# A change to a kernel

A Trainium2 kernel in raw Bass. Each change is traced through the code before it is run; then its result is given, and at the end why.

## The inputs

From the reference program:

~~~python
kernel_name = 'mk_decoder_preln_d1_seqx_r4_e64f81'
~~~

The reference program's inputs, by name, type and shape:

~~~text
x: float32 [8, 256, 512]
ctx_2048: float32 [8, 256, 512]
L0_attn_Wq: float32 [512, 512]
L0_attn_Wk: float32 [512, 128]
L0_attn_Wv: float32 [512, 128]
L0_attn_Wo: float32 [512, 512]
L0_xattn_ssm_kernel: float32 [32, 512]
L0_xattn_D: float32 [32]
L0_ffn_w_gate: float32 [2048, 512]
L0_ffn_w_up: float32 [2048, 512]
L0_ffn_w_down: float32 [512, 2048]
L0_ffn_subln_weight: float32 [2048]
~~~

## The kernel

This version passes the check below. Parts that the changes do not touch are left out, as marked.

~~~python
from contextlib import ExitStack
import concourse.bass as bass
from concourse import mybir
ALU = mybir.AluOpType
ACT = mybir.ActivationFunctionType
AX = mybir.AxisListType
BF16 = mybir.dt.bfloat16
F32 = mybir.dt.float32
F32R = mybir.dt.float32r
I32 = mybir.dt.int32
P = 128
B, T, C = 8, 256, 512
TT = T // P
CK = C // P
HKV, G, DH = 4, 4, 32
HQ = HKV * G
NV = TT * HKV
H2, HD = 32, 8
# ... lines 19 to 34 stand in the diff
    def at(self, turn, n):
        return turn * self.per + n
def wait(eng, signal, turn, n):
    eng.wait_ge(signal.sem, signal.at(turn, n))
def apart(eng):
    eng.nop(nofuse=True)
def spread(ap, n):
    return ap[:, :, None].broadcast_to([ap.shape[0], ap.shape[1], n])
def attention(nc, ctx, m, x, ctxt, wq, wv, wo, ssm, dskip, wall, krows):
    def sb(name, shape, dt=F32):
        return ctx.enter_context(nc.sbuf_tensor(name, shape, dt))
    def sig(name, per=1):
        return Signal(ctx.enter_context(nc.semaphore(name)), per)
    NH = NV + TT * HQ
    wq_s, wv_s, wo_s = sb("wq_s", [P, CK, C]), sb("wv_s", [P, CK, P]), sb("wo_s", [P, CK, C])
# ... lines 50 to 53 left out
    xn, xt = sb("xn", [P, TT, C]), sb("xt", [P, CK, T])
    xn2 = sb("xn2", [P, TT, C])
# ... lines 56 to 58 left out
    qn, vn = sb("qn", [P, TT, C]), sb("vn", [P, TT, P])
    qpart = [m.kv[r].rearrange("p l n -> p (l n)")[:, 0:G * T] for r in range(2)]
    qx = sb("qx", [P, HKV, G * T])
    kparts = sb("kparts", [P, NV, 2, 2, DH])
    kx = sb("kx", [P, HKV, T])
    vo = sb("vo", [P, TT, P])
    pt = m.big.rearrange("p (s k n) -> p s k n", s=TT, k=HKV)
    yt = sb("yt", [P, G, T])
    osq = sb("osq", [P, C])
    half = sb("half", [P, TT])
# ... lines 69 to 78 stand in the diff
    s_xt, s_xte, s_q, s_v = sig("s_xt", 2), sig("s_xte", 2), sig("s_q", 2), sig("s_v")
    s_sq, s_vn, s_khi, s_klo = sig("s_sq", 3), sig("s_vn"), sig("s_khi"), sig("s_klo")
    s_ssq, s_ve2, s_nr, s_qn, s_ks = sig("s_ssq", 2), sig("s_ve2"), sig("s_nr", 11), sig("s_qn", 2), sig("s_ks")
    s_qt, s_qhi, s_qlo, s_kt, s_kx = sig("s_qt", 2), sig("s_qhi", 2), sig("s_qlo", 2), sig("s_kt", 2), sig("s_kx", 2)
    s_sc, s_e, s_vo, s_den, s_pv = sig("s_sc", 16), sig("s_e", 16), sig("s_vo"), sig("s_den", 2), sig("s_pv", 2)
    s_rd, s_y, s_wo = sig("s_rd", 2), sig("s_y", 2), sig("s_wo", 2)
    s_sso, s_ve3, s_ro, s_x1 = sig("s_sso", 2), sig("s_ve3"), sig("s_ro"), sig("s_x1", 2)
    s_bn2, s_mv2, s_ve4, s_rs4, s_xn2 = sig("s_bn2", 2), sig("s_mv2", 2), sig("s_ve4"), sig("s_rs4"), sig("s_xn2", 2)
    s_q2t, s_q2e = sig("s_q2t", 2), sig("s_q2e", 2)
    d_ws = [sig("d_ws0"), sig("d_ws1")]
    s_abs = sig("s_abs", 2)
    c_sum, c_tot, c_mean, c_scale = (sig(n) for n in ("c_sum", "c_tot", "c_mean", "c_scale"))
    def score(n):
        return n // 4, n // 2 % 2, n % 2
    block = ctx.enter_context(nc.Block())
    @block.sync
    def _(sp):
        def spread_q(i):
            wait(sp, s_qhi, i, 2)
            wait(sp, s_qlo, i, 2)
            for kv in range(HKV):
                for row in range(4):
                    sp.dma_start(qx[row * DH:(row + 1) * DH, kv, :], qpart[row % 2][kv * DH:(kv + 1) * DH, :]
                                 ).then_inc(d_qx[kv].sem, 16)
# ... lines 103 to 111 left out
        sp.dma_start(kp[:, P - 1:P - 1 + L], ssm).then_inc(d_k.sem, 16)
        sp.dma_start(dk[:], dskip.rearrange("(h o) -> h o", o=1)).then_inc(d_k.sem, 16)
# ... lines 114 to 116 left out
        sp.dma_start(krows[:, :], kp[:]).then_inc(d_kp.sem, 16)
        for r in range(2):
            sp.dma_start(wst[:, r, :], wall[r]).then_inc(d_ws[r].sem, 16)
        spread_q(1)
        with sp.Fori(2, B - 1) as i:
            spread_q(i)
            for r in range(2):
                wait(sp, s_abs, i - 2, r + 1)
                sp.dma_start(wst[:, r, :], wall[bass.ds((i - 1) * 2 + r, 1)].rearrange("o p n -> (o p) n")
                             ).then_inc(d_ws[r].sem, 16)
        spread_q(B - 1)
# ... lines 128 to 136 stand in the diff
            wait(pe, s_xn, i, t + 1)
            for k in range(CK):
                mm = pe.transpose(TB[:, t, k * P:(k + 1) * P], xn[:, t, k * P:(k + 1) * P], m.ident[:])
            mm.then_inc(s_xt.sem, 1)
        def v(i, t):
            wait(pe, s_xte, i, t + 1)
            for k in range(CK):
                mm = pe.matmul(TB[:, 0, t * P:(t + 1) * P], xt[:, k, t * P:(t + 1) * P], wv_s[:, k, :],
                               start=(k == 0), stop=(k == CK - 1))
            if t == TT - 1:
                mm.then_inc(s_v.sem, 1)
        def q(i, t, k, bank=MB):
            mm = pe.matmul(bank[:, t, :], xt[:, k, t * P:(t + 1) * P], wq_s[:, k, :],
                           start=(k == 0), stop=(k == CK - 1))
            if k == CK - 1:
                mm.then_inc(s_q.sem, 1)
        def qk_transpose(i, after=True):
            wait(pe, s_klo, i, 1)
            for t in range(TT):
# ... lines 156 to 158 left out
                for k in range(CK):
                    mm = pe.transpose(TB[:, t, k * P:(k + 1) * P], qn[:, t, k * P:(k + 1) * P], m.ident[:])
                mm.then_inc(s_qt.sem, 1)
            for kv in range(HKV):
                for t in range(TT):
                    mm = pe.transpose(MB[:, kv // 2, (kv % 2 * TT + t) * P:(kv % 2 * TT + t + 1) * P],
                                      kparts[:, t * HKV + kv, :, :, :].rearrange("p a b d -> p (a b d)"), m.ident[:])
                if kv % 2 == 1:
                    mm.then_inc(s_kt.sem, 1)
        def scores(i, n):
            kv, s, gp = score(n)
            if n % 4 == 0:
                wait(pe, d_qx[kv], i, 4 * 16)
# ... lines 172 to 175 left out
            pe.matmul(SB[:, n % 2, :], kx[:, kv, s * P:(s + 1) * P].bitcast(F32R),
                      qx[:, kv, gp * C:(gp + 1) * C].bitcast(F32R), start=True, stop=True).then_inc(s_sc.sem, 1)
        def q2_transpose(i, t, has_next=True):
# ... lines 179 to 181 left out
            for k in range(CK):
                mm = pe.transpose(TB[:, t, k * P:(k + 1) * P], xn2[:, t, k * P:(k + 1) * P], m.ident[:])
            mm.then_inc(s_q2t.sem, 1)
        def sum_weights(i):
            for gp in range(2):
                for s in range(TT):
                    for kv in range(HKV):
                        if s == 0 and kv == 0:
                            wait(pe, s_e, i, 15 + gp)
                        mm = pe.matmul(SB[kv * DH:(kv + 1) * DH, gp, :], m.ones[:, 0:DH],
                                       pt[:, s, kv, gp * C:(gp + 1) * C], start=(s == 0), stop=(s == TT - 1))
                mm.then_inc(s_den.sem, 1)
        def sum_values(i):
            wait(pe, s_vo, i, 1)
            for gp in range(2):
                for s in range(TT):
                    for kv in range(HKV):
                        mm = pe.matmul(OB[kv * DH:(kv + 1) * DH, gp, :], vo[:, s, kv * DH:(kv + 1) * DH],
                                       pt[:, s, kv, gp * C:(gp + 1) * C], start=(s == 0), stop=(s == TT - 1))
                mm.then_inc(s_pv.sem, 1)
        def project(i, first):
            if first:
                pe.wait_ge(d_wo.sem, 16)
            for t in range(TT):
                for k in range(CK):
                    if t == 0 and k % 2 == 0:
                        wait(pe, s_y, i, k // 2 + 1)
                    mm = pe.matmul(OB[:, t, :], yt[:, k, t * P:(t + 1) * P], wo_s[:, k, :],
                                   start=(k == 0), stop=(k == CK - 1))
                mm.then_inc(s_wo.sem, 1)
# ... lines 212 to 257 left out
        qk_transpose(0, after=False)
# ... lines 259 to 264 left out
        with pe.Fori(1, B - 2) as i:
            turn(i)
        turn(B - 2)
        turn(B - 1, has_next=False)
        pe.wait_ge(m.d_toep[0].sem, 16)
        pe.wait_ge(m.s_kv.sem, 1)
        pe.wait_ge(c_mean.sem, 1)
        convolutions(pe, m, 0).then_inc(m.s_conv.sem, 1)
        for t in range(TT):
            wait(pe, s_q2e, B - 2, t + 1)
            q2_transpose(B - 1, t, has_next=False)
    @block.scalar
    def _(act):
        def x_out(i, t):
            wait(act, s_xt, i, t + 1)
            act.copy(xt[:, :, t * P:(t + 1) * P], TB[:, t, :].rearrange("p (k t) -> p k t", k=CK)
                     ).then_inc(s_xte.sem, 1)
        def v_out(i, first=False):
            v = TB[:, 0, 0:TT * P]
            wait(act, s_v, i, 1)
            act.activation(sq[:, 0:TT * P], v, ACT.Square).then_inc(s_sq.sem, 1)
            act.copy(kparts[:, :, 0, :, :].bitcast(F32R),
                     v.rearrange("p (n d) -> p n d", d=DH)[:, :, None, :].broadcast_to([P, NV, 2, DH])
                     ).then_inc(s_khi.sem, 1)
            if not first:
                wait(act, s_vo, i - 1, 1)
            act.copy(vn.rearrange("p t n -> p (t n)"), v).then_inc(s_vn.sem, 1)
        def q_square(i, t, bank=MB):
            wait(act, s_q, i, t + 1)
            act.activation(sq[:, TT * P + t * C:TT * P + (t + 1) * C], bank[:, t, :], ACT.Square
                           ).then_inc(s_sq.sem, 1)
        def qk_out(i):
            for t in range(TT):
                wait(act, s_qt, i, t + 1)
                act.copy(qpart[0].rearrange("p (g t) -> p g t", g=G)[:, :, t * P:(t + 1) * P].bitcast(F32R),
                         TB[:, t, :].rearrange("p (k t) -> p k t", k=CK)).then_inc(s_qhi.sem, 1)
            for h in range(2):
                wait(act, s_kt, i, h + 1)
                act.copy(kx[:, 2 * h:2 * h + 2, :].rearrange("p k t -> p (k t)").bitcast(F32R), MB[:, h, :]
                         ).then_inc(s_kx.sem, 1)
        def exponential(i, n):
            kv, s, gp = score(n)
# ... lines 307 to 309 left out
            c = s * HKV + kv
            act.activation(pt[:, s, kv, gp * C:(gp + 1) * C], SB[:, n % 2, :],
                           ACT.Exp, scale=kscale[:, c:c + 1]).then_inc(s_e.sem, 1)
        def q2_out(i, t):
            wait(act, s_q2t, i, t + 1)
            act.copy(m.qo.rearrange("p l b n -> p l (b n)")[:, :, bass.ds(i * T + t * P, P)],
                     TB[:, t, :].rearrange("p (k t) -> p k t", k=CK)).then_inc(s_q2e.sem, 1)
        def project(i, has_prev):
            for t in range(TT):
# ... lines 319 to 323 left out
                act.activation(osq[:], OB[:, t, :], ACT.Square, accum_out=sso[:, t:t + 1]
                               ).then_inc(s_sso.sem, 1)
        def weight_sums(i):
            for r in range(2):
                act.wait_ge(d_ws[r].sem, i * 16)
                act.activation(wst[:, r, :], wst[:, r, :], ACT.Abs,
                               accum_out=m.wabs[:, bass.ds((i - 1) * 2 + r, 1)]).then_inc(s_abs.sem, 1)
# ... lines 331 to 361 left out
        v_out(0, first=True)
# ... lines 363 to 372 left out
        with act.Fori(1, B - 2) as i:
            turn(i)
        turn(B - 2)
        turn(B - 1, has_next=False)
        for t in range(TT):
            q2_out(B - 1, t)
    @block.vector
    def _(dve):
        def row(i, t):
            return m.x[:, bass.ds(t * B + i, 1), :].rearrange("p o c -> p (o c)")
# ... lines 383 to 392 left out
        def rows_in(i, first=False):
            layer_norm_stats(i, stats, mv, ve1, s_bn1, s_mv1, s_ve1)
            wait(dve, s_rs1, i, 1)
            for t in range(TT):
                if not first:
                    wait(dve, s_xt, i - 1, t + 1)
                nc.vector.tensor_scalar(xn[:, t, :], row(i, t), mv[:, t, 0:1], rs1[:, t:t + 1],
                                        ALU.subtract, ALU.mult).then_inc(s_xn.sem, 1)
        def k_low(i):
            wait(dve, s_khi, i, 1)
            wait(dve, s_vn, i, 1)
            nc.vector.tensor_tensor(kparts[:, :, 1, :, :].bitcast(F32R),
                                    TB[:, 0, 0:TT * P].rearrange("p (n d) -> p n d", d=DH)[:, :, None, :]
                                    .broadcast_to([P, NV, 2, DH]),
                                    kparts[:, :, 0, :, :], ALU.subtract).then_inc(s_klo.sem, 1)
        def qk_norms(i):
            for part, (lo, hi) in enumerate(((0, NV + HQ), (NV + HQ, NH))):
                wait(dve, s_sq, i, part + 2)
# ... lines 411 to 413 left out
            nc.vector.tensor_scalar(ve2[:], ssq[:], 1.0 / DH, RMS_EPS, ALU.mult, ALU.add).then_inc(s_ve2.sem, 1)
# ... lines 415 to 418 left out
            nc.vector.tensor_scalar(rqk[:].bitcast(I32), nt[:].bitcast(I32), -1.0, RSQRT_GUESS, ALU.mult, ALU.add
                                    ).then_inc(s_nr.sem, 1)
            for k in range(3):
                wait(dve, s_nr, i, 3 * k + 2)
                nc.vector.tensor_tensor(nt[:], rqk[:], rqk[:], ALU.mult).then_inc(s_nr.sem, 1)
                wait(dve, s_nr, i, 3 * k + 3)
                nc.vector.scalar_tensor_tensor(nt[:], nt[:], -0.5, ve2[:], ALU.mult, ALU.mult).then_inc(s_nr.sem, 1)
                wait(dve, s_nr, i, 3 * k + 4)
                nc.vector.scalar_tensor_tensor(rqk[:], nt[:], 1.5, rqk[:], ALU.add, ALU.mult).then_inc(s_nr.sem, 1)
        def q_normalise(i, bank=MB):
            wait(dve, s_nr, i, 11)
            for t in range(TT):
                nc.vector.tensor_tensor(qn[:, t, :].rearrange("p (h d) -> p h d", d=DH),
                                        bank[:, t, :].rearrange("p (h d) -> p h d", d=DH),
                                        spread(rqk[:, NV + t * HQ:NV + (t + 1) * HQ], DH), ALU.mult
                                        ).then_inc(s_qn.sem, 1)
        def k_scales(i, first=False):
            if not first:
                wait(dve, s_e, i - 1, 16)
            nc.vector.tensor_scalar(kscale[:], rqk[:, 0:NV], 1.0, None, ALU.mult).then_inc(s_ks.sem, 1)
# ... lines 439 to 446 left out
        def invert_sums(i, gp):
            wait(dve, s_den, i, gp + 1)
            nc.vector.reciprocal(y[:, gp * C:(gp + 1) * C], SB[:, gp, :]).then_inc(s_rd.sem, 1)
        def outputs(i, gp):
            wait(dve, s_pv, i, gp + 1)
            wait(dve, s_rd, i, gp + 1)
            nc.vector.tensor_tensor(y[:, gp * C:(gp + 1) * C], OB[:, gp, :], y[:, gp * C:(gp + 1) * C], ALU.mult
                                    ).then_inc(s_y.sem, 1)
        def residual(i):
            wait(dve, s_sso, i, 2)
            nc.vector.tensor_scalar(ve3[:], sso[:], 1.0 / C, RMS_EPS, ALU.mult, ALU.add).then_inc(s_ve3.sem, 1)
            wait(dve, s_ro, i, 1)
            for t in range(TT):
                nc.vector.scalar_tensor_tensor(row(i, t), OB[:, t, :], ro[:, t:t + 1], row(i, t),
                                               ALU.mult, ALU.add).then_inc(s_x1.sem, 1)
# ... lines 462 to 464 left out
            for t in range(TT):
                nc.vector.tensor_scalar(xn2[:, t, :], row(i, t), mv2[:, t, 0:1], rs4[:, t:t + 1],
                                        ALU.subtract, ALU.mult).then_inc(s_xn2.sem, 1)
        def weight_sums():
            dve.wait_ge(s_abs.sem, WCH)
            nc.vector.tensor_reduce(wsum[:], m.wabs.rearrange("p (w k) -> p w k", w=3), AX.X, ALU.add
                                    ).then_inc(c_sum.sem, 1)
        def weight_means():
            dve.wait_ge(c_tot.sem, 1)
            nc.vector.tensor_scalar(m.wmean[:], MB[:, 0, 0:3], 1.0 / (FF * C), Q_EPS, ALU.mult, ALU.max
# ... lines 475 to 478 left out
            nc.vector.tensor_copy(m.wscale.rearrange("p (w k) -> p w k", w=3), spread(wrec[:], WCH // 3))
# ... lines 480 to 509 left out
        rows_in(0, first=True)
# ... lines 511 to 515 left out
        k_scales(0, first=True)
        q_low(0)
        dve.wait_ge(d_x.sem, TT * 16)
        dve.wait_ge(d_k.sem, 32)
        nc.vector.tensor_tensor(kp[:, P - 1:P], kp[:, P - 1:P], dk[:], ALU.add).then_inc(c_kp.sem, 1)
        turn(0, has_prev=False)
        with dve.Fori(1, B - 2) as i:
            turn(i)
        turn(B - 2, rows=False)
        turn(B - 1, has_next=False)
    @block.gpsimd
    def _(pool):
# ... lines 528 to 530 left out
        def values(i, first=False):
            wait(pool, s_vn, i, 1)
            if not first:
                wait(pool, s_pv, i - 1, 2)
# ... lines 535 to 542 left out
            power(rs4, ve4, s_ve4, s_rs4, i)
        nc.gpsimd.memset(m.ident[:], 0.0).then_inc(c_ident.sem, 1)
        pool.wait_ge(c_ident.sem, 1)
        nc.gpsimd.affine_select(out=m.ident[:], in_=m.ident[:], compare_op=ALU.not_equal, fill=1.0, base=0,
                                pattern=[[-1, P]], channel_multiplier=1).then_inc(c_ident.sem, 1)
        pool.wait_ge(c_half.sem, 1)
        power(rs1, ve1, s_ve1, s_rs1, 0)
        values(0, first=True)
        power(rs1, ve1, s_ve1, s_rs1, 1)
        turn(0)
# ... lines 553 to 582 stand in the diff
        return Signal(ctx.enter_context(nc.semaphore(name)), per)
    NB = LB * B
# ... lines 585 to 664 stand in the diff
            act.activation(wst[:, r, :], wst[:, r, :], ACT.Identity, bias=m.magic[:, 0:1],
                           scale=m.wscale[:, bass.ds(n, 1)]).then_inc(s_rnd.sem, 1)
            act.wait_ge(s_rnd.sem, 2 * n + r + 1)
            apart(act)
            act.activation(m.wt[:, bass.ds(n, 1), r * HALF:(r + 1) * HALF].rearrange("p o n -> p (o n)"),
                           wst[:, r, :], ACT.Sign, bias=m.magic[:, 1:2]).then_inc(s_tern.sem, 1)
        def load_next(n, r):
# ... lines 672 to 690 stand in the diff
        add_up(dve, 0, 0)
        with dve.Fori(1, PR - 1) as i:
            for r in range(2):
                dve.wait_ge(s_red.sem, 2 * i + r - 1)
                multiply(dve, 2 * i + r, r)
                add_up(dve, 2 * i + r - 1, 1 - r)
    return sync, tensor, scalar, vector, gpsimd, multiply, add_up
def ffn(nc, ctx, m, g, out, multiply, add_up):
    def sb(name, shape, dt=F32):
        return ctx.enter_context(nc.sbuf_tensor(name, shape, dt))
    def two(name, shape, dt=F32):
        return [sb(f"{name}{r}", shape, dt) for r in range(2)]
    def sig(name, per=1):
        return Signal(ctx.enter_context(nc.semaphore("f_" + name)), per)
    IC = FF // C
    FK = FF // P
    gate_w, up_w = m.wt[:, 0:4, :], m.wt[:, 4:8, :]
# ... lines 708 to 715 stand in the diff
    conv_part = sb("conv_part", [P, LB, P])
    st, mv, ve, rs = sb("st", [P, 6]), sb("mv3", [P, 2]), sb("ve", [P, 1]), sb("rs", [P, 1])
    xn, xq32, xq = sb("xn3", [P, C]), sb("xq32", [P, C]), two("xq", [P, C], BF16)
    mx, cl, rc, s127, cx, cx2 = (sb(n, [P, 1]) for n in ("mx", "cl", "rc", "s127", "cx", "cx2"))
    cf_all = sb("cf_all", [P, NT])
    xqt = two("xqt", [P, CK, P], BF16)
    rl, r2 = ([kv[:, r * C:(r + 1) * C] for r in range(2)] for kv in (kv0, kv1))
    a = [t[:] for t in toep]
    asq, ss = sb("asq", [P, C]), sb("ss", [P, IC])
# ... lines 725 to 736 stand in the diff
    nbb = NB.rearrange("p a b -> p (a b)").bitcast(BF16)
    d_g, c_ident, c_half, c_w3 = (sig(n) for n in ("g_in", "ident", "half", "w3"))
    s_turned, s_x2, s_bn, s_mv, s_ve, s_rs, s_xn = (sig(n) for n in (
        "turned", "x2", "bn", "mv", "ve", "rs", "xn"))
    s_mx, s_cl, s_rc, s_s127, s_cx, s_cx2, s_cf = (sig(n) for n in ("mx", "cl", "rc", "s127", "cx", "cx2", "cf"))
    s_x32, s_xq, s_xqt, s_xqe = (sig(n) for n in ("x32", "xq", "xqt", "xqe"))
    s_g, s_u, s_rl, s_r2, s_a, s_as, s_w, s_mb4 = (sig(n, IC) for n in ("g", "u", "rl", "r2", "a", "as", "w", "mb4"))
    s_sm, s_cc, s_var, s_r4, s_mb, s_cr, s_bm, s_rb, s_qs, s_fd = (sig(n) for n in (
        "sm", "cc", "var", "r4", "mb", "cr", "bm", "rb", "qs", "fd"))
    s_a32, s_a8, s_a8t, s_dn, s_fin = (sig(n) for n in ("a32", "a8", "a8t", "dn", "fin"))
    s_a8e = sig("a8e", 2)
    d_place = sig("d_place", 16)
    d_o = [sig("d_o0"), sig("d_o1")]
    outv = out.rearrange("b (t p) c -> (b t) p c", p=P)
    def schedule(turn, fori):
        turn(0, 0, after=False, last=False)
        turn(1, 1, last=False)
# ... lines 754 to 760 left out
    def sync(sp):
        def place(t, half=0):
            sp.dma_start(conv_part[:], qo[:, :, bass.ds(t * T - half * (B * T - P), P)]).then_inc(d_place.sem, 16)
# ... lines 764 to 766 left out
        def store(t, r, half=0):
            wait(sp, s_fin, t, 1)
            sp.dma_start(outv[bass.ds(t * TT - half * (NT - 1), 1)].rearrange("o p c -> (o p) c"), ot[r][:]
                         ).then_inc(d_o[r].sem, 16)
        sp.wait_ge(m.s_red.sem, H2 // 2)
        place(2)
        sp.wait_ge(m.s_tern.sem, 2 * WCH)
        sp.dma_start(gb[:], g.rearrange("(o n) -> o n", o=1).broadcast_to([P, FF])).then_inc(d_g.sem, 16)
# ... lines 775 to 779 left out
        sp.wait_ge(m.s_red.sem, H2)
        place_next(B, 1)
        store(3, 1)
        with sp.Fori(2, 4) as i:
# ... lines 784 to 786 left out
        for t in range(B, B + 3):
            place_next(t + 5, 1)
            store(t, t % 2, 1)
        for t in range(B + 3, NT):
# ... lines 791 to 793 left out
    def tensor(pe):
        def turn_conv_part(t, part=conv_part, bank=TB):
            if part is conv_part:
                wait(pe, d_place, t - 2, 16)
                wait(pe, s_x2, t - 1, 1)
            for k in range(LB):
                mm = pe.transpose(bank[:, k * P:(k + 1) * P], part[:, k, :], m.ident[:])
            mm.then_inc(s_turned.sem, 1)
        def turn_rows(t, r, bank=tbb, behind=True):
# ... lines 803 to 805 left out
            for k in range(CK):
                mm = pe.transpose(bank[:, k * P:(k + 1) * P], xq[r][:, k * P:(k + 1) * P], identb[:])
            mm.then_inc(s_xqt.sem, 1)
        def turn_act(t, r, first=False):
            wait(pe, s_a8, t, 1)
            if not first:
                wait(pe, s_a8e, t - 1, 2)
            for k in range(FK):
                mm = pe.transpose(nbb[:, k * P:(k + 1) * P], act8[r][:, k * P:(k + 1) * P], identb[:])
            mm.then_inc(s_a8t.sem, 1)
        def down(t, first=False):
            if not first:
                wait(pe, s_fin, t - 1, 1)
            for k in range(FK):
                if k % (FK // 2) == 0:
                    wait(pe, s_a8e, t, k // (FK // 2) + 1)
                mm = pe.matmul(DB, act8t[:, k, :], down_w[:, k, :], start=(k == 0), stop=(k == FK - 1))
            mm.then_inc(s_dn.sem, 1)
        def turn(t, r, after=True, last=True, rows=True, more=True, stored=True, pair=None):
            wait(pe, s_xqe, t, 1)
            for n in range(IC):
# ... lines 827 to 830 left out
                for bank, wt, s in ((GB, gate_w, s_g), (UB, up_w, s_u)):
                    for k in range(CK):
                        mm = pe.matmul(bank[:, n % 2, :], xqt[r][:, k, :], wt[:, k, n * C:(n + 1) * C],
                                       start=(k == 0), stop=(k == CK - 1))
                    mm.then_inc(s.sem, 1)
                if n == 0 and rows:
                    turn_conv_part(t + 2)
                if n == 1 and last:
                    turn_act(t - 2, r, first=not stored and r == 0)
                if n == 2 and more:
                    turn_rows(t + 1, 1 - r, behind=rows)
# ... lines 842 to 848 stand in the diff
        turn_rows(0, 0, first_rows, behind=False)
        pe.wait_ge(m.s_tern.sem, 2 * WCH)
        schedule(turn, pe.Fori)
        for t in (NT - 2, NT - 1):
            turn_act(t, t % 2)
            down(t)
    def scalar(act):
        def relu(t, n):
            wait(act, s_g, t, n + 1)
            act.activation(rl[n % 2][:], GB[:, n % 2, :], ACT.Relu).then_inc(s_rl.sem, 1)
            wait(act, s_rl, t, n + 1)
            act.activation(r2[n % 2][:], rl[n % 2][:], ACT.Square).then_inc(s_r2.sem, 1)
        def square(t, n, after=True):
# ... lines 862 to 867 left out
            act.activation(asq[:], a[n % 2][:], ACT.Square, accum_out=ss[:, n:n + 1]).then_inc(s_as.sem, 1)
        def rows_out(t, r, bank=tbb):
            wait(act, s_xqt, t, 1)
            act.copy(xqt[r].rearrange("p k t -> p (k t)"), bank[:, 0:C]).then_inc(s_xqe.sem, 1)
# ... lines 872 to 874 left out
        def turn(t, r, after=True, last=True, rows=True, more=True, stored=True, pair=None):
# ... lines 876 to 887 left out
        rows_out(0, 0, first_rows)
        schedule(turn, act.Fori)
        quantise(NT - 1, 1)
    def vector(dve):
        def row(t):
            return m.x[:, bass.ds(t, 1), :].rearrange("p o c -> p (o c)")
        def rows_x2(t, bank=TB):
            wait(dve, s_turned, t, 1)
            nc.vector.tensor_tensor(row(t), bank, row(t), ALU.add).then_inc(s_x2.sem, 1)
# ... lines 897 to 907 left out
        def rows_norm(t):
            wait(dve, s_rs, t, 1)
            nc.vector.tensor_scalar(xn[:], row(t), mv[:, 0:1], rs[:], ALU.subtract, ALU.mult).then_inc(s_xn.sem, 1)
# ... lines 911 to 913 left out
        def rows_scale(t):
# ... lines 915 to 918 left out
            nc.vector.tensor_scalar(cx[:], cl[:], 1.0 / 127.0, None, ALU.mult).then_inc(s_cx.sem, 1)
            wait(dve, s_rc, t, 1)
            nc.vector.tensor_scalar(s127[:], rc[:], 127.0, None, ALU.mult).then_inc(s_s127.sem, 1)
            wait(dve, s_cx, t, 1)
            nc.vector.tensor_scalar(cx2[:], cx[:], cx[:], w3[:], ALU.mult, ALU.mult).then_inc(s_cx2.sem, 1)
        def rows_int(t, r):
            wait(dve, s_s127, t, 1)
            nc.vector.tensor_scalar(xq32[:], xn[:], s127[:], MAGIC, ALU.mult, ALU.add).then_inc(s_x32.sem, 1)
            wait(dve, s_cx2, t, 1)
            nc.vector.tensor_scalar(cf_all[:, bass.ds(t, 1)], cx2[:], cx[:], None, ALU.mult).then_inc(s_cf.sem, 1)
            wait(dve, s_x32, t, 1)
            nc.vector.tensor_scalar(xq[r][:], xq32[:], -MAGIC, None, ALU.add).then_inc(s_xq.sem, 1)
        def chunk(t, n, after=True):
# ... lines 932 to 937 left out
            nc.vector.tensor_tensor(a[n % 2][:], UB[:, n % 2, :], r2[n % 2][:], ALU.mult).then_inc(s_a.sem, 1)
        def greatest(t, n, r):
            wait(dve, s_w, t, n + 1)
            nc.vector.tensor_reduce(mb4[:, n:n + 1], act_w[r][:, n * C:(n + 1) * C], AX.X, ALU.max,
                                    apply_absolute_value=True).then_inc(s_mb4.sem, 1)
        def scale(t, r):
            cf = cf_all[:, bass.ds(t, 1)]
            wait(dve, s_as, t, IC)
            nc.vector.tensor_reduce(sm[:], ss[:], AX.X, ALU.add).then_inc(s_sm.sem, 1)
            nc.vector.tensor_scalar(cc[:], cf, cf, 1.0 / FF, ALU.mult, ALU.mult).then_inc(s_cc.sem, 1)
            wait(dve, s_cc, t, 1)
            wait(dve, s_sm, t, 1)
            nc.vector.tensor_scalar(var[:], sm[:], cc[:], SUB_EPS, ALU.mult, ALU.add).then_inc(s_var.sem, 1)
            wait(dve, s_mb4, t, IC)
            nc.vector.tensor_reduce(mb[:], mb4[:], AX.X, ALU.max).then_inc(s_mb.sem, 1)
        def scale_b(t, r):
            cf = cf_all[:, bass.ds(t, 1)]
            wait(dve, s_r4, t, 1)
            nc.vector.tensor_scalar(cr[:], r4[:], cf, None, ALU.mult).then_inc(s_cr.sem, 1)
            wait(dve, s_mb, t, 1)
            wait(dve, s_cr, t, 1)
            nc.vector.tensor_scalar(bm[:], mb[:], cr[:], Q_EPS, ALU.mult, ALU.max).then_inc(s_bm.sem, 1)
# ... lines 960 to 962 left out
            nc.vector.tensor_scalar(qs[:], rb[:], cr[:], 127.0, ALU.mult, ALU.mult).then_inc(s_qs.sem, 1)
            nc.vector.tensor_scalar(fd[r][:], bm[:], m.wmean[:, 2:3], 1.0 / 127.0, ALU.mult, ALU.mult
                                    ).then_inc(s_fd.sem, 1)
        def act_out(t, h):
            wait(dve, s_a8t, t, 1)
            half_k, half_n = FK // 2, FF // 2
            nc.vector.tensor_copy(act8t[:, h * half_k:(h + 1) * half_k, :].rearrange("p k t -> p (k t)"),
                                  nbb[:, h * half_n:(h + 1) * half_n]).then_inc(s_a8e.sem, 1)
        def final(t, r, stores):
# ... lines 972 to 975 left out
            nc.vector.scalar_tensor_tensor(ot[r][:], DB, fd[r][:], row(t), ALU.mult, ALU.add).then_inc(s_fin.sem, 1)
        def turn(t, r, after=True, last=True, rows=True, more=True, stored=True, pair=None):
# ... lines 978 to 982 left out
            if rows:
                rows_x2(t + 2)
# ... lines 985 to 995 left out
            if last:
# ... lines 997 to 1003 left out
            if last:
# ... lines 1005 to 1011 left out
                rows_scale(t + 2)
            greatest(t, 2, r)
            if rows:
                rows_int(t + 2, r)
            if last:
                final(t - 2, r, pair - 1 if stored else None)
        nc.vector.memset(half[:], -0.5).then_inc(c_half.sem, 1)
        nc.vector.tensor_scalar(w3[:], m.wmean[:, 0:1], m.wmean[:, 0:1], m.wmean[:, 1:2], ALU.mult, ALU.mult
                                ).then_inc(c_w3.sem, 1)
# ... lines 1021 to 1032 stand in the diff
        rows_norm(0)
        rows_greatest(0)
        rows_scale(0)
        rows_int(0, 0)
        rows_x2(1)
        rows_stats(1)
        add_up(dve, odd, 1)
        rows_mean(1)
        rows_var(1)
        schedule(turn, dve.Fori)
        greatest(NT - 1, 3, 1)
        scale(NT - 1, 1)
        scale_b(NT - 1, 1)
        for t in (NT - 2, NT - 1):
            for h in range(2):
                act_out(t, h)
            final(t, t % 2, NT // 2 - 1)
    def gpsimd(pool):
# ... lines 1051 to 1053 left out
        def weigh(t, n, r):
            wait(pool, s_a, t, n + 1)
            nc.gpsimd.tensor_tensor(act_w[r][:, n * C:(n + 1) * C], a[n % 2][:], gb[:, n * C:(n + 1) * C], ALU.mult
                                    ).then_inc(s_w.sem, 1)
        def integers(t, r):
            wait(pool, s_a32, t, 1)
            apart(pool)
            nc.gpsimd.tensor_scalar(act8[r][:], act32, 1.0, -MAGIC, ALU.mult, ALU.add).then_inc(s_a8.sem, 1)
        def turn(t, r, after=True, last=True, rows=True, more=True, stored=True, pair=None):
# ... lines 1063 to 1080 left out
        schedule(turn, pool.Fori)
# ... lines 1082 to 1086 left out
def decoder_layer(nc, x, ctxt, wq, wv, wo, ssm, dskip, wall, g, out):
    krows = nc.dram_tensor("krows", (H2, KROW), F32, kind="Internal").ap()
    with ExitStack() as ctx:
        def sb(name, shape, dt=F32):
            return ctx.enter_context(nc.sbuf_tensor(name, shape, dt))
        m = Memory()
        m.x = sb("x_all", [P, NT, C])
        m.qo = sb("qo", [P, LB, B, T])
        m.big = sb("big", [P, 8192])[:]
        m.ident, m.ones = sb("ident", [P, P]), sb("ones", [P, P])
        m.magic = sb("magic", [P, 2])
        m.wabs, m.wscale, m.wmean = sb("wabs", [P, WCH]), sb("wscale", [P, WCH]), sb("wmean", [P, 3])
# ... lines 1099 to 1104 stand in the diff
            m.wst = stage.enter_context(nc.sbuf_tensor("wst", [P, 2, FF], F32))
            attention(nc, stage, m, x, ctxt, wq, wv, wo, ssm, dskip, wall, krows)
# ... lines 1107 to 1113 stand in the diff
        def _(sp):
            conv_sync(sp)
            ffn_sync(sp)
        @block.tensor
        def _(pe):
            conv_tensor(pe)
            ffn_tensor(pe)
        @block.scalar
        def _(act):
# ... lines 1123 to 1128 left out
        @block.gpsimd
        def _(pool):
            conv_gpsimd(pool)
            ffn_gpsimd(pool)
def kernel(**inputs):
    import numpy as np
    import concourse.bacc as bacc
    from concourse.bass_utils import run_bass_kernel_spmd
    f = {k: np.ascontiguousarray(v) for k, v in inputs.items()}
# ... lines 1138 to 1144 stand in the diff
    arrays = {"x": f["x"], "ctxt": ctxt, "wq": wq, "wv": f["L0_attn_Wv"], "wo": wo,
              "ssm": f["L0_xattn_ssm_kernel"], "dskip": f["L0_xattn_D"], "wall": wall,
              "g": f["L0_ffn_subln_weight"]}
    arrays = {k: np.ascontiguousarray(v) for k, v in arrays.items()}
    nc = bacc.Bacc("TRN2", target_bir_lowering=False, num_devices=1)
    aps = [nc.dram_tensor(f"in_{k}", v.shape, mybir.dt.from_np(v.dtype), kind="ExternalInput").ap()
           for k, v in arrays.items()]
    out = nc.dram_tensor("out_y", (B, T, C), F32, kind="ExternalOutput").ap()
    decoder_layer(nc, *aps, out)
    r = run_bass_kernel_spmd(nc, [{f"in_{k}": v for k, v in arrays.items()}], core_ids=[0])
    return r.results[0]["out_y"]
~~~

## The check

Each version is built for the chip and then run in the instruction-level simulator with its race detector on. The run must end, and the outputs must be finite and agree with the reference within bounds. A version can fail by a data race, a semaphore race, a deadlock, NaN or inf, wrong values, a read of memory that it has not written, or a refusal by the build. The simulator fills memory that was never written with NaN and refuses most reads of bytes that still belong to an earlier tile.

## Change 1, to the kernel above

~~~diff
--- before.py
+++ after.py
@@ -19,16 +19,17 @@
 L = C
 LB = L // P
 PAIRS = HD * (HD + 1) // 2
+WIDE = 64
+CW = HD + HD // 2
+SHIFTS = 3
+EW = CW
 KROW = 640
 FF = 2048
 NT = B * TT
 WCH = 12
 LN_EPS, RMS_EPS, SUB_EPS, Q_EPS = 1e-5, 1.1920929e-07, 1e-6, 1e-5
 RSQRT_GUESS = float(0x5F3759DF)
-TAIL = 3
 MAGIC = 12582912.0
-def pair_at(i):
-    return i * HD - i * (i - 1) // 2
 class Signal:
     def __init__(self, sem, per):
         self.sem, self.per = sem, per
@@ -69,10 +70,9 @@
     wsum, wrec = sb("wsum", [P, 3]), sb("wrec", [P, 3])
     kp, dk = sb("kp", [H2, KROW]), sb("dk", [H2, 1])
     wst = m.wst
-    context01 = sb("context01", [P, 2, LB * B * HD])
     SB, MB, OB, TB = m.ps[:, 0:2, :], m.ps[:, 2:4, :], m.ps[:, 4:6, :], m.ps[:, 6:8, :]
     d_wv, d_wq, d_wo, d_x0, d_x1, d_x = (sig(n) for n in ("d_wv", "d_wq", "d_wo", "d_x0", "d_x1", "d_x"))
-    d_k, d_kp, d_c01, d_c = (sig(n) for n in ("d_k", "d_kp", "d_c01", "d_c"))
+    d_k, d_kp = sig("d_k"), sig("d_kp")
     d_qx = [sig(f"d_qx{kv}", 4 * 16) for kv in range(HKV)]
     c_ident, c_half, c_ones, c_pad, c_kp = (sig(n) for n in ("c_ident", "c_half", "c_ones", "c_pad", "c_kp"))
     s_bn1, s_mv1, s_ve1, s_rs1, s_xn = sig("s_bn1", 2), sig("s_mv1", 2), sig("s_ve1"), sig("s_rs1"), sig("s_xn", 2)
@@ -128,9 +128,11 @@
         sp.wait_ge(d_kp.sem, 16)
         for r in range(2):
             load_toeplitz(sp, m, krows, r, r)
-        sp.dma_start(context01[:], ctxt[:, 0:2, :]).then_inc(d_c01.sem, 16)
-        wait(sp, s_pv, B - 1, 2)
-        sp.dma_start(m.big.rearrange("p (h n) -> p h n", h=H2)[:, 2:, :], ctxt[:, 2:, :]).then_inc(d_c.sem, 16)
+        for r in range(2):
+            load_context(sp, m, ctxt, r, r)
+        for r in range(2):
+            sp.wait_ge(m.s_kv.sem, r + 1)
+            load_context(sp, m, ctxt, 2 + r, r)
     @block.tensor
     def _(pe):
         def x_transpose(i, t):
@@ -553,30 +555,34 @@
         with pool.Fori(1, B - 2) as i:
             turn(i)
         turn(B - 2, rows=False)
-        pool.wait_ge(d_c01.sem, 16)
         wait(pool, s_sc, B - 1, 16)
         for r in range(2):
-            context_products(nc, m, context01[:, r, :], r).then_inc(m.s_kv.sem, 1)
+            pool.wait_ge(m.d_ctx[r].sem, 16)
+            context_products(nc, m, r, 0).then_inc(m.s_kv.sem, 1)
         turn(B - 1, has_next=False, rows=False)
-        pool.wait_ge(d_c.sem, 16)
 def load_toeplitz(eng, m, krows, h, r):
     eng.dma_start(m.toep[r][:], bass.AP(krows.tensor, h * KROW, [[1, P], [1, L]])).then_inc(m.d_toep[r].sem, 16)
-def context_products(nc, m, context, r):
-    n_lb = LB * B
-    c = context.rearrange("p (n d) -> p n d", d=HD)
-    kv = m.kv[r].rearrange("p l (b s) -> p (l b) s", s=PAIRS)
-    for i in range(HD):
-        n = HD - i
-        last = nc.gpsimd.tensor_tensor(kv[:, :, pair_at(i):pair_at(i) + n], c[:, :, i:HD],
-                                       c[:, :, i:i + 1].broadcast_to([P, n_lb, n]), ALU.mult)
-    return last
+def load_context(eng, m, ctxt, h, r):
+    eng.dma_start(m.ctx[r].rearrange("p n d -> p (n d)"), ctxt[bass.ds(h, 1)].rearrange("o p n -> (o p) n")
+                  ).then_inc(m.d_ctx[r].sem, 16)
+def window(t, at, *dims):
+    return bass.AP(t.tensor, t.offset + at, [t.ap[0], *[list(d) for d in dims]])
+def context_products(nc, m, r, first):
+    c, kv = m.ctx[r][:], m.kv[r].rearrange("p l (b s) -> p (l b) s", s=PAIRS)
+    n = HD // 2 - first
+    nc.gpsimd.tensor_tensor(kv[:, :, first * HD:HD * HD // 2].rearrange("p n (d i) -> p n d i", i=HD),
+                            window(c, 0, (CW, LB * B), (0, n), (1, HD)),
+                            window(c, first, (CW, LB * B), (1, n), (1, HD)), ALU.mult)
+    return nc.gpsimd.tensor_tensor(kv[:, :, HD * HD // 2:PAIRS], c[:, :, 0:HD // 2], c[:, :, HD // 2:HD], ALU.mult)
 def convolutions(pe, m, r):
     for lb in range(LB):
         for d in range(lb + 1):
-            mm = pe.matmul(m.ps[:, LB * r + lb, 0:B * PAIRS], m.toep[r][:, d * P:(d + 1) * P],
-                           m.kv[r][:, lb - d, :], start=(d == 0), stop=(d == lb))
+            mm = pe.matmul(m.ps[:, LB * r + lb, :].rearrange("p (b s) -> p b s", s=WIDE)[:, :, 0:PAIRS],
+                           m.toep[r][:, d * P:(d + 1) * P],
+                           m.kv[r][:, lb - d, :].rearrange("p (b s) -> p b s", s=PAIRS),
+                           start=(d == 0), stop=(d == lb))
     return mm
-def convolve(nc, ctx, m, wall, krows):
+def convolve(nc, ctx, m, ctxt, wall, krows):
     def sb(name, shape, dt=F32):
         return ctx.enter_context(nc.sbuf_tensor(name, shape, dt))
     def sig(name, per=1):
@@ -585,80 +591,103 @@
     HALF = FF // 2
     wst = m.wst
     qo = m.qo.rearrange("p l b n -> p (l b) n")
-    ys = [sb(f"ys{r}", [P, LB, B * PAIRS]) for r in range(2)]
-    z = [sb(f"z{r}", [P, NB, HD, HD]) for r in range(2)]
+    ys = [sb(f"ys{r}", [P, NB, SHIFTS, EW]) for r in range(2)]
+    qd = [sb(f"qd{r}", [P, NB, 2, HD]) for r in range(2)]
+    z = [m.big[:, (2 + r) * FF:(3 + r) * FF].rearrange("p (n i j) -> p n i j", i=HD, j=HD) for r in range(2)]
     d_wc = [sig("d_wc0"), sig("d_wc1")]
-    s_ys, s_z, s_z0, s_red = (sig(n) for n in ("s_ys", "s_z", "s_z0", "s_red"))
+    s_ys, s_qd, s_z1, s_z2, s_red, s_sq = (sig(n) for n in ("s_ys", "s_qd", "s_z1", "s_z2", "s_red", "s_csq"))
     s_rnd, s_tern = sig("s_rnd"), sig("s_tern")
-    m.s_ys, m.s_red, m.s_tern, m.ys, m.z = s_ys, s_red, s_tern, ys, z
-    PR = H2 // 2
-    def multiply_feature(eng, h, r, i):
-        y = ys[r].rearrange("p l (b s) -> p (l b) s", s=PAIRS)
-        n, at = HD - i, pair_at(i)
-        last = eng.tensor_tensor(z[r][:, :, i:HD, i], y[:, :, at:at + n],
-                                 qo[:, :, bass.ds(h * HD + i, 1)].broadcast_to([P, NB, n]), ALU.mult)
-        if i < HD - 1:
-            last = eng.tensor_tensor(z[r][:, :, i, i + 1:HD], y[:, :, at + 1:at + n],
-                                     qo[:, :, bass.ds(h * HD + i + 1, n - 1)], ALU.mult)
-        return last
-    def multiply(dve, h, r, first=1):
+    m.s_z1, m.s_red, m.s_tern, m.ys = s_z1, s_red, s_tern, ys
+    PR, H = H2 // 2, HD // 2
+    def sums(r):
+        return m.ps[:, LB * r:LB * (r + 1), :].rearrange("p l (b s) -> p (l b) s", s=WIDE)
+    def multiply(dve, h, r):
         dve.wait_ge(s_ys.sem, h + 1)
-        for i in range(first, HD):
-            last = multiply_feature(nc.vector, h, r, i)
-        last.then_inc(s_z.sem, 1)
+        dve.wait_ge(s_qd.sem, h + 1)
+        y, q = sums(r), qd[r][:]
+        nc.vector.tensor_tensor(z[r][:, :, :, 0:H].rearrange("p n j d -> p n d j"),
+                                y[:, :, 0:H * HD].rearrange("p n (d j) -> p n d j", j=HD),
+                                window(q, 0, (2 * HD, NB), (1, H), (1, HD)), ALU.mult)
+        nc.vector.tensor_tensor(z[r][:, :, :, H].rearrange("p n (a j) -> p n a j", j=H),
+                                y[:, :, H * HD:PAIRS][:, :, None, :].broadcast_to([P, NB, 2, H]),
+                                window(q, H, (2 * HD, NB), (H, 2), (1, H)), ALU.mult).then_inc(s_z1.sem, 1)
     def add_up(dve, h, r):
-        dve.wait_ge(s_z.sem, h + 1)
-        dve.wait_ge(s_z0.sem, h + 1)
+        dve.wait_ge(s_z1.sem, h + 1)
+        dve.wait_ge(s_z2.sem, h + 1)
         apart(dve)
         nc.vector.tensor_reduce(qo[:, :, bass.ds(h * HD, HD)], z[r][:], AX.X, ALU.add).then_inc(s_red.sem, 1)
     def load_weights(eng, n, r):
         eng.dma_start(wst[:, r, :], wall[bass.ds(n, 1), :, r * HALF:(r + 1) * HALF].rearrange("o p n -> (o p) n")
                       ).then_inc(d_wc[r].sem, 16)
     def sync(sp):
+        def toeplitz(i, r):
+            sp.wait_ge(m.s_conv.sem, 2 * i + r - 1)
+            load_toeplitz(sp, m, krows, 2 * i + r, r)
+        def context(i, r):
+            sp.wait_ge(m.s_kv.sem, 2 * i + r - 1)
+            sp.wait_ge(s_sq.sem, 2 * i + r - 3)
+            load_context(sp, m, ctxt, 2 * i + r, r)
         for r in range(2):
             load_weights(sp, 0, r)
-        with sp.Fori(1, PR) as i:
+        with sp.Fori(1, PR - 1) as i:
             for r in range(2):
-                sp.wait_ge(m.s_conv.sem, 2 * i + r - 1)
-                load_toeplitz(sp, m, krows, 2 * i + r, r)
+                toeplitz(i, r)
+                context(i + 1, r)
+        for r in range(2):
+            toeplitz(PR - 1, r)
     def gpsimd(pool):
-        def multiply_some(h, r, first=False, features=1):
+        def multiply_shifted(h, r, first=False):
             pool.wait_ge(s_ys.sem, h + 1)
+            pool.wait_ge(s_qd.sem, h + 1)
             if not first:
                 pool.wait_ge(s_red.sem, h - 1)
-            for i in range(features):
-                last = multiply_feature(nc.gpsimd, h, r, i)
-            last.then_inc(s_z0.sem, 1)
+            nc.gpsimd.tensor_tensor(z[r][:, :, :, HD - SHIFTS:HD].rearrange("p n j d -> p n d j"),
+                                    window(ys[r][:], SHIFTS - 1, (SHIFTS * EW, NB), (EW - 1, SHIFTS), (1, HD)),
+                                    window(qd[r][:], HD - 1, (2 * HD, NB), (-1, SHIFTS), (1, HD)), ALU.mult
+                                    ).then_inc(s_z2.sem, 1)
         def turn(i, r, first=False):
             h = 2 * i + r
             pool.wait_ge(m.s_conv.sem, h - 1)
-            context = m.big.rearrange("p (h n) -> p h n", h=H2)[:, bass.ds(h, 1), :].rearrange("p o n -> p (o n)")
-            context_products(nc, m, context, r).then_inc(m.s_kv.sem, 1)
-            multiply_some(h - 2, r, first)
+            pool.wait_ge(m.d_ctx[r].sem, 16 * (i + 1))
+            context_products(nc, m, r, 1).then_inc(m.s_kv.sem, 1)
+            multiply_shifted(h - 2, r, first)
         for r in range(2):
             turn(1, r, first=True)
         with pool.Fori(2, PR) as i:
             for r in range(2):
                 turn(i, r)
         for r in range(2):
-            multiply_some(H2 - 2 + r, r, features=TAIL)
+            multiply_shifted(H2 - 2 + r, r)
     def tensor(pe):
-        def conv(h, r, heads_loaded):
+        def conv(h, r, heads_loaded, first=False):
             pe.wait_ge(m.d_toep[r].sem, heads_loaded * 16)
             pe.wait_ge(m.s_kv.sem, h + 1)
+            if not first:
+                pe.wait_ge(s_sq.sem, h - 1)
             convolutions(pe, m, r).then_inc(m.s_conv.sem, 1)
-        conv(1, 1, 1)
+        conv(1, 1, 1, first=True)
         with pe.Fori(1, PR) as i:
             for r in range(2):
-                pe.wait_ge(s_ys.sem, 2 * i + r - 1)
+                pe.wait_ge(s_z1.sem, 2 * i + r - 1)
                 conv(2 * i + r, r, i + 1)
     def scalar(act):
-        def empty(r, conv_count):
-            act.wait_ge(m.s_conv.sem, conv_count)
-            act.copy(ys[r][:], m.ps[:, LB * r:LB * (r + 1), 0:B * PAIRS]).then_inc(s_ys.sem, 1)
-        def copy_is_free(count):
-            act.wait_ge(s_z.sem, count)
-            act.wait_ge(s_z0.sem, count)
+        def empty(h, r, first=False):
+            act.wait_ge(m.s_conv.sem, h + 1)
+            if not first:
+                act.wait_ge(s_z2.sem, h - 1)
+            y = sums(r)[:, :, HD:H * HD].rearrange("p n (d i) -> p n d i", i=HD)
+            act.copy(ys[r][:, :, :, SHIFTS:SHIFTS + HD], y)
+            act.copy(ys[r][:, :, :, 0:SHIFTS], y[:, :, :, HD - SHIFTS:HD]).then_inc(s_ys.sem, 1)
+        def squares(h, r, loads):
+            act.wait_ge(m.d_ctx[r].sem, loads * 16)
+            act.activation(m.kv[r].rearrange("p l (b s) -> p (l b) s", s=PAIRS)[:, :, 0:HD],
+                           m.ctx[r][:, :, 0:HD], ACT.Square).then_inc(s_sq.sem, 1)
+        def double(h, r, first=False):
+            if not first:
+                act.wait_ge(s_z1.sem, h - 1)
+                act.wait_ge(s_z2.sem, h - 1)
+            act.copy(qd[r][:], qo[:, :, bass.ds(h * HD, HD)][:, :, None, :].broadcast_to([P, NB, 2, HD])
+                     ).then_inc(s_qd.sem, 1)
         def ternary(n, r):
             act.wait_ge(d_wc[r].sem, (n + 1) * 16)
             apart(act)
@@ -672,19 +701,27 @@
             act.wait_ge(s_tern.sem, 2 * n + r + 1)
             load_weights(act, n + 1, r)
         for r in range(2):
-            empty(r, r + 1)
+            double(r, r, first=True)
+        for r in range(2):
+            empty(r, r, first=True)
+            squares(2 + r, r, 2)
+            double(2 + r, r)
             ternary(0, r)
         with act.Fori(1, WCH) as i:
             for r in range(2):
                 load_next(i - 1, r)
             for r in range(2):
-                copy_is_free(2 * i + r - 1)
-                empty(r, 2 * i + r + 1)
+                empty(2 * i + r, r)
+                squares(2 * i + r + 2, r, i + 2)
+                double(2 * i + r + 2, r)
                 ternary(i, r)
-        with act.Fori(WCH, PR) as i:
+        with act.Fori(WCH, PR - 1) as i:
             for r in range(2):
-                copy_is_free(2 * i + r - 1)
-                empty(r, 2 * i + r + 1)
+                empty(2 * i + r, r)
+                squares(2 * i + r + 2, r, i + 2)
+                double(2 * i + r + 2, r)
+        for r in range(2):
+            empty(H2 - 2 + r, r)
     def vector(dve):
         multiply(dve, 0, 0)
         multiply(dve, 1, 1)
@@ -708,8 +745,7 @@
     down_w = m.wt[:, 8:12, :].rearrange("p a (b n) -> p (a b) n", n=C)
     qo = m.qo.rearrange("p l b n -> p l (b n)")
     toep, kv0, kv1 = m.toep, m.kv[0].rearrange("p l n -> p (l n)"), m.kv[1].rearrange("p l n -> p (l n)")
-    ys = [y.rearrange("p l n -> p (l n)") for y in m.ys]
-    z = [v.rearrange("p n i j -> p (n i j)") for v in m.z]
+    ys = [y.rearrange("p n d e -> p (n d e)") for y in m.ys]
     gb = m.wst.rearrange("p a n -> p (a n)")
     identb = sb("identb", [P, P], BF16)
     half, w3 = sb("fhalf", [P, 1]), sb("w3", [P, 1])
@@ -725,12 +761,12 @@
     act_w = [m.big[:, 0:FF], m.big[:, FF:2 * FF]]
     act32 = m.big[:, 2 * FF:3 * FF]
     act8 = [y.bitcast(BF16)[:, 0:FF] for y in ys]
-    act8t = z[1].bitcast(BF16)[:, 0:FF].rearrange("p (k t) -> p k t", k=FK)
+    act8t = sb("act8t", [P, FK, P], BF16)
     mb4 = sb("mb4", [P, IC])
     cc, sm, var, r4, cr, mb, bm, rb, qs = (sb(n, [P, 1]) for n in (
         "cc", "sm", "var", "r4", "cr", "mb", "bm", "rb", "qs"))
     fd = two("fd", [P, 1])
-    ot = [z[0][:, r * C:(r + 1) * C] for r in range(2)]
+    ot = two("ot", [P, C])
     GB, UB, TB, NB, DB = m.ps[:, 0:2, :], m.ps[:, 2:4, :], m.ps[:, 4, :], m.ps[:, 5:7, :], m.ps[:, 7, :]
     tbb = TB.bitcast(BF16)
     first_bank, first_rows = GB[:, 0, :], UB[:, 0, :].bitcast(BF16)
@@ -842,7 +878,7 @@
             if last:
                 down(t - 2, first=not stored and r == 0)
         pe.wait_ge(m.s_red.sem, H2 // 2)
-        pe.wait_ge(m.s_ys.sem, H2)
+        pe.wait_ge(m.s_z1.sem, H2)
         turn_conv_part(0, qo[:, :, 0:P], first_bank)
         turn_conv_part(1, qo[:, :, T:T + P])
         pe.wait_ge(c_ident.sem, 2)
@@ -1021,12 +1057,12 @@
         dve.wait_ge(c_w3.sem, 1)
         odd, even = H2 - 1, H2 - 2
         dve.wait_ge(m.s_red.sem, even - 1)
-        multiply(dve, even, 0, first=TAIL)
+        multiply(dve, even, 0)
         add_up(dve, even - 1, 1)
         rows_x2(0, first_bank)
         rows_stats(0)
         dve.wait_ge(m.s_red.sem, odd - 1)
-        multiply(dve, odd, 1, first=TAIL)
+        multiply(dve, odd, 1)
         rows_mean(0)
         rows_var(0)
         add_up(dve, even, 0)
@@ -1099,6 +1135,8 @@
         m.ps = ctx.enter_context(nc.psum_tensor("ps", [P, 8, 512], F32))
         m.toep = [sb(f"toep{r}", [P, L]) for r in range(2)]
         m.kv = [sb(f"kv{r}", [P, LB, B * PAIRS]) for r in range(2)]
+        m.ctx = [sb(f"ctx{r}", [P, LB * B, CW]) for r in range(2)]
+        m.d_ctx = [Signal(ctx.enter_context(nc.semaphore(f"d_ctx{r}")), 16) for r in range(2)]
         m.d_toep = [Signal(ctx.enter_context(nc.semaphore(f"d_toep{r}")), 16) for r in range(2)]
         m.s_kv, m.s_conv = (Signal(ctx.enter_context(nc.semaphore(n)), 1) for n in ("s_kv", "s_conv"))
         with ExitStack() as stage:
@@ -1107,7 +1145,7 @@
         m.wt = sb("wt", [P, WCH, FF], BF16)
         m.wst = sb("wst2", [P, 2, FF // 2])
         conv_sync, conv_tensor, conv_scalar, conv_vector, conv_gpsimd, multiply, add_up = convolve(
-            nc, ctx, m, wall, krows)
+            nc, ctx, m, ctxt, wall, krows)
         ffn_sync, ffn_tensor, ffn_scalar, ffn_vector, ffn_gpsimd = ffn(nc, ctx, m, g, out, multiply, add_up)
         block = ctx.enter_context(nc.Block())
         @block.sync
@@ -1138,7 +1176,8 @@
     wq = f["L0_attn_Wq"].reshape(C, HKV, G, DH).transpose(0, 2, 1, 3).reshape(C, C)
     wo = f["L0_attn_Wo"].reshape(HKV, G, DH, C).transpose(1, 0, 2, 3).reshape(C, C)
     ctxt = f["ctx_2048"].transpose(2, 0, 1).reshape(LB, P, B, T)[:, ::-1].transpose(1, 0, 2, 3)
-    ctxt = ctxt.reshape(P, LB * B, H2, HD).transpose(0, 2, 1, 3).reshape(P, H2, LB * B * HD)
+    ctxt = ctxt.reshape(P, LB * B, H2, HD).transpose(2, 0, 1, 3)
+    ctxt = np.concatenate([ctxt, ctxt[..., 0:CW - HD]], -1).reshape(H2, P, LB * B * CW)
     wall = np.concatenate([
         f["L0_ffn_w_gate"].T.reshape(4, P, FF), f["L0_ffn_w_up"].T.reshape(4, P, FF),
         f["L0_ffn_w_down"].T.reshape(4, 4, P, C).transpose(0, 2, 1, 3).reshape(4, P, FF)])
~~~

### Trace

1. Hunks in order.
   - Constants: `WIDE=64`, `CW=12`, `SHIFTS=3`, `EW=12`. `TAIL` and `pair_at` go.
   - Attention: `context01`, `d_c01` and `d_c` go. `load_context` fills `m.ctx[r]` for heads 0 to 3, counted on `m.d_ctx[r]`.
   - Helpers: `context_products` is regrouped by shift, and `convolutions` writes each PSUM bank at a 64-word pitch.
   - `convolve`: `ys` is reshaped, `qd` is new, and `z` moves into `m.big[4096:8192]`. Semaphores `s_qd`, `s_z1`, `s_z2` and `s_sq` are new. All five engine programs change.
   - `ffn`: `act8t` and `ot` get their own buffers. PE waits on `s_z1` where it waited on `s_ys`, and the two late `multiply` calls lose `first=TAIL`.
   - `decoder_layer` allocates `ctx0/1`. The host moves the head axis first and repeats four features.

2. Do the products form the right pairs? The host row is c0..c7,c0..c3. With `first=0` the two windows give c[i]·c[i+d], d=0..3, and the greatest index is 7+3=10, below 12. The final four are c[0:4]·c[4:8], shift 4, so 32+4=36. With `first=1`, slots 8:32 take d=1..3 (`n=3`), and ACT `squares` writes slots 0:8. The values hold and the two engines write disjoint bytes.

3. Does the recombination index correctly? Row s of `ys` holds y[5..7] at 0:3 and y[0..7] at 3:11. The Pool window reads 11s+2+j, which is 12s+3+(j-d) with d=s+1. That gives 2..9, 13..20 and 24..31. Element 11 of each row is unwritten and none of the three ranges holds 11, 23 or 35. `qd` is read at 7-s+j, at most 14 of 16. DVE reads q[d+j], at most 10, and q[4+4a+j], at most 11. Columns 0:4, 4 and 5:8 fill all eight columns of `z`, and `tensor_reduce` sums them.

4. Are the operands legal? DVE `multiply` has one PSUM input and one SBUF input. Pool touches only SBUF, as the Trainium skill's PSUM page requires. Each new pattern has at most three free dimensions. Matmul N is 8·36=288, and its last word is 7·64+35=483, inside one bank. The gaps 36..63 are never read.

5. Could `m.ctx` be overwritten early? In attention, `sp.wait_ge(m.s_kv.sem, r + 1)` precedes the second load. In `convolve`, `context(2,0)` is head 4 and waits for `s_kv` 3 and `s_sq` 1, so head 2 has been read by both Pool and ACT. At i=14 heads 30 and 31 are loaded. ACT then wants `loads`=16, and buffer 0 has loads 0,2,...,30, sixteen of them. Each load is consumed before the next is issued, so this place is ordered.

6. Could ACT and DVE meet in a PSUM bank, or PE overwrite it? `multiply(h)` waits `s_ys` h+1, which `empty(h)` gives after both copies. `conv(2)` waits `s_z1` 1 and `s_sq` 1. `squares(2)` follows `empty(0)` on ACT, a strict FIFO by the skill's TensorE page. In the middle, `conv(16)` waits `s_z1` 15 and `s_sq` 15, which are `multiply(14)` and `squares(16)`. For kv, `squares(2)` comes after `empty(0)` saw `s_conv` 1, and Pool waits `s_conv` h-1. These accesses are ordered.

7. Does the first round move? ACT doubles heads 0 and 1, empties 0, squares 2, then `double(2,0)` wants `s_z1` 1 and `s_z2` 1. DVE `multiply(0)` needs `s_ys` 1 and `s_qd` 1. Pool finishes `context_products` for head 2, then `multiply_shifted(0)` needs the same pair. Both are available. The PE waits of step 6 are then met, so the steady loop has no cycle.

8. Storage of `z`: attention uses all of `big` as `pt`, but the convolution stands in a later block. In `ffn`, `act_w` takes 0:4096 and `act32` takes 4096:6144, formerly `z[0]`. DVE runs `add_up(dve, even, 0)` before `schedule`; the lines that write `act32` are left out. In `act8`, 1152 fp32 words give 2304 bf16, above 2048. Printed late growth is ctx 3 KiB, qd 4, act8t 4 and ot 4 against 16 KiB of removed `z`. Attention grows by 3-2=1 KiB, and its whole total cannot be formed because lines are left out.

9. The changed PE wait at the tail of the convolution. PE runs
   `pe.wait_ge(m.s_red.sem, H2 // 2)`
   `pe.wait_ge(m.s_z1.sem, H2)`
   `turn_conv_part(0, qo[:, :, 0:P], first_bank)`.
   Which instructions bring `s_z1` to 32? Only `multiply` increments it, once a head. DVE's `vector` does heads 0 and 1, then `Fori(1, 15)` does heads 2..29. The count there is 30.

10. DVE in `ffn` then runs, in printed order, `multiply(dve, even, 0)`, which gives `s_z1` 31; `add_up(even - 1, 1)`; `rows_x2(0, first_bank)`; `rows_stats(0)`; and only then `multiply(dve, odd, 1)`, which would give 32. `rows_x2(0)` begins with `wait(dve, s_turned, t, 1)`, that is `s_turned` ≥ 1.

11. Can anything else raise `s_turned`? Its increment is at the end of `turn_conv_part`, and the first such call stands behind the `s_z1` ≥ 32 wait on the same PE stream. So PE waits for `multiply(31)`, and DVE cannot issue it until PE has transposed rows 0. Could DVE reach head 31 by another route? `multiply` has no other call in the printed lines and the stream is in order. Before the change PE waited on `s_ys`, which ACT raised to 32 without passing through this point. Now each side holds the other at `s_z1`=31 and `s_turned`=0.

12. Weighing. Indices, PSUM handoffs and buffer reuse close by the lines above. The cycle between PE and DVE does not depend on timing and is met once head 30 is multiplied, before any output row is stored. A space refusal is possible but nothing printed supports it. The forecast is a run that stops on this cycle.

Verdict before the run: it deadlocks (chance of passing: 3 in 100).

### Result

The version deadlocked.

~~~text
DeadlockException: Deadlock detected!
simulate(): machine quiescent with 33 timeline(s) still parked — deadlock:
  core 0 I-1797: parked on SemWait { wait: SyncWait { sync_type: semaphore, id: 186, ant_name: Some("f_turned"), wait_mode: sem_ge_imm, wait_value: Some(3), wait_reg: None }, receive_overhead_ns: 0 }
  core 0 I-1957: parked on SemWait { wait: SyncWait { sync_type: semaphore, id: 176, ant_name: Some("s_z1"), wait_mode: sem_ge_imm, wait_value: Some(32), wait_reg: None }, receive_overhead_ns: 29 }
  core 0 I-2901: parked on SemWait { wait: SyncWait { sync_type: semaphore, id: 202, ant_name: Some("f_xqt"), wait_mode: sem_ge_imm, wait_value: Some(1), wait_reg: None }, receive_overhead_ns: 8 }
[cut]
~~~

## Trying a fix

Steps 9 to 11 found this: I-1957 is PE at `s_z1` 32; I-2901 is ACT behind it at `f_xqt` 1. I-1797, `f_turned` 3, is likely SP; DVE's wait is cut. Bank 0 needs 31, bank 4 needs 32, so the wait must be split.

~~~diff
--- before.py
+++ after.py
@@ -879,6 +879,7 @@
                 down(t - 2, first=not stored and r == 0)
         pe.wait_ge(m.s_red.sem, H2 // 2)
+        pe.wait_ge(m.s_z1.sem, H2 - 1)
+        turn_conv_part(0, qo[:, :, 0:P], first_bank)
         pe.wait_ge(m.s_z1.sem, H2)
-        turn_conv_part(0, qo[:, :, 0:P], first_bank)
         turn_conv_part(1, qo[:, :, T:T + P])
         pe.wait_ge(c_ident.sem, 2)
~~~

Count 31 shows that head 30 has left banks 0 to 3, so rows 0 may be transposed into bank 0. That frees `rows_x2(0)`, `multiply(31)` and then count 32, which guards bank 4. No space or total changes. The remaining risk is a race between the reused `big` or `ys` and left-out writers, or a wrong value that the deadlock hid; a pass is the likelier outcome. Chance of passing: 85 in 100.

The patched version passed the check.

The pass confirms that splitting the wait frees the cycle, and under the race detector no race in the reused `big` or `ys` and no wrong value appeared; the patched version was not run on a chip. It cures the fault: rows 0 start after head 30, and bank 4 stays guarded until head 31 is read. Nothing of the change is given up. Assigning I-1797 to SP was a guess at left-out lines.

## Why change 1 failed

The deciding rule comes from the code: each engine's stream runs in order, and a wait is hopeless when the increment it needs stands behind work that waits for it in turn. Before the change PE waited here on `s_ys`, which ACT raised without passing through DVE's row work. The debugging skill page counts unsatisfiable waits as a cause of hangs, so a chip would hang too; not run.

The trace in hindsight. The forecast rests on the right cause, and steps 9 to 11 decided it. The failing run confirms the PE side; the printed part of the message does not show DVE's wait for `s_turned` 1.

Recounted and holding: 30 increments from heads 0 to 29; `conv(16)` at 15 and 15; the sixteenth load on buffer 0 for head 30; 1152 words giving 2304 bf16.

Step 8 left the writers of `act32` and the attention space total on left-out lines. The failing version was built and simulated, which settles the space doubt. The patched version ran to the end with no race reported and agreeing outputs, so the check found no fault in the `act32` reuse. The trace named no second fault, and the runs showed none.

To carry over. When a wait is moved to a semaphore that another engine raises, find the instruction giving the count waited for and check that no earlier wait on that engine's stream needs work behind the moved wait. If the count is then lowered, check which memory, here PSUM banks, the outstanding instructions still read or write.
